# A change to a kernel

A Trainium2 kernel in Tile. Each change is traced through the code before it is run; then its result is given, and at the end why.

## The inputs

From the reference program:

~~~python
kernel_name = 'mk_sandwich_d1_jaxref_r4_4ada02'
~~~

The reference program's inputs, by name, type and shape:

~~~text
L0_attn_x: float32 [2, 2048, 256]
L0_attn_g: float32 [1]
L0_attn_uv_w: float32 [1152, 256]
L0_attn_gamma: float32 [2, 128]
L0_attn_beta: float32 [2, 128]
L0_attn_w_rel: float32 [511]
L0_attn_o_w: float32 [256, 512]
L0_attn_res_scale: float32 [256]
L0_ffn_gate_weight: float32 [32, 256]
L0_ffn_e_score_correction_bias: float32 [32]
L0_ffn_experts_gate_up: float32 [32, 256, 256]
L0_ffn_experts_down: float32 [32, 256, 128]
L0_ffn_shared_gate_w: float32 [256, 256]
L0_ffn_shared_up_w: float32 [256, 256]
L0_ffn_shared_down_w: float32 [256, 256]
~~~

## The kernel

This version passes the check below. Parts that the changes do not touch are left out, as marked.

~~~python
import math
from contextlib import ExitStack
import concourse.bass as bass
import concourse.tile as tile
from concourse import mybir
from concourse.bass import ts, ds
from concourse.masks import make_identity
from concourse._compat import with_exitstack
F32 = mybir.dt.float32
F32R = mybir.dt.float32r
BF16 = mybir.dt.bfloat16
I32 = mybir.dt.int32
AF = mybir.ActivationFunctionType
ALU = mybir.AluOpType
AX = mybir.AxisListType
PSUM = bass.MemoryType.PSUM
DRAM = bass.MemoryType.DRAM
P = 128
B, L, D = 2, 2048, 256
S = 128
E = 2 * D
NT = B * L
BLK = 512
TB = BLK // P
NB = L // BLK
NJ = L // P
NBLK = NT // BLK
DC = D // P
EC = E // P
NEXP, INNER, TOPK = 32, 128, 6
SI = 2 * INNER
# ... lines 32 to 35 left out
TOEP_LEFT = 384
TOEP_I0 = L - BLK
TOEP_COLS = TOEP_LEFT + BLK
TOEP_LEN = TOEP_COLS + P - 1
SENTINEL = -1.0e38
TAKEN = -2.0e38
REGION = NT
CAP = 768
HALF = CAP // 2
HT = HALF // P
EARLY = HALF
OV = 28
OV_LIST = 2 * P
OV_TILES = (REGION - CAP) // P
OV_MAX = 160
# ... lines 51 to 58 stand in the diff
        mybir.DependencyInfo(mybir.DependencyClass.Sync, mybir.DependencyReason.DATA),
        reason=why,
    )
def in_order(tc, later, earlier):
    tc.add_manual_dep(
        later.ins, earlier.ins.name,
        mybir.DependencyInfo(mybir.DependencyClass.NoSync, mybir.DependencyReason.DATA),
        reason="the later one waits for longer",
    )
@with_exitstack
def sandwich_kernel(ctx: ExitStack, tc: tile.TileContext, a):
    nc = tc.nc
    isq = 1.0 / math.sqrt(S)
# ... lines 72 to 80 stand in the diff
    x1_d = [dram.tile([P, TB, D], F32, name=f"x1_d{i}") for i in range(NBLK)]
    xs = dram.tile([NEXP * REGION, ROW], F32, name="xs")
    planes = [dram.tile([NT + CAP, D], F32, name=f"plane{i}") for i in range(2)]
    ov_d = dram.tile([OV_LIST, 4], F32, name="ov_d")
    def x_rows(blk):
        return a["x"][ts(blk, BLK), :].rearrange("(c p) d -> p c d", p=P)
    tctx = ExitStack()
    tok = tctx.enter_context(tc.tile_pool(name="tok", bufs=1, side="right"))
    actx = ExitStack()
    att = actx.enter_context(tc.tile_pool(name="att", bufs=1))
    pctx = ExitStack()
    proj = pctx.enter_context(tc.tile_pool(name="proj", bufs=1, side="right"))
    def x4(name):
        return tok.tile([P, TB, D], F32, tag="x4", bufs=3, name=name)
# ... lines 95 to 100 left out
    def f512(name):
        return proj.tile([P, BLK], F32, tag="f", bufs=7, name=name)
    def split(hi, lo, src, on_act=True):
        if on_act:
            nc.scalar.activation(hi, src, AF.Copy)
        else:
            nc.vector.tensor_copy(hi, src)
        nc.vector.tensor_tensor(lo, src, hi.bitcast(F32), ALU.subtract)
    def load_uv(lo, n, dc):
        raw = f512("w_uv_raw")
        nc.scalar.dma_start(out=raw[:, :n], in_=uv_w[:, dc, lo : lo + n])
        split(w_uv_h[:, dc, lo : lo + n], w_uv_l[:, dc, lo : lo + n], raw[:, :n])
    ident = const.tile([P, P], F32, name="ident")
    make_identity(nc, ident)
    gb_sb = const.tile([P, 8], F32, name="gb_sb")
    nc.sync.dma_start(out=gb_sb, in_=a["gb"])
    g_sb = const.tile([P, 1], F32, name="g_sb")
    nc.sync.dma_start(out=g_sb, in_=a["g"].partition_broadcast(P))
    for dc in range(DC):
        load_uv(2 * E, S, dc)
    for lo in (E, 0):
        for dc in range(DC):
            load_uv(lo, E, dc)
    half_neg = const.tile([P, TB], F32, name="half_neg")
    nc.gpsimd.memset(half_neg, -0.5)
    w_last = const.tile([P, 1], F32, name="w_last")
    nc.sync.dma_start(
        out=w_last, in_=a["w_pad"][TOEP_LEN - 1 : TOEP_LEN].partition_broadcast(P)
    )
    wb = const.tile([P, 1], F32, name="wb")
    nc.vector.tensor_scalar(wb, w_last, isq, None, ALU.mult)
# ... lines 132 to 140 stand in the diff
    base_bc = const.tile([P, NEXP], F32, name="base_bc")
    tokbase = const.tile([P, TB], F32, name="tokbase")
    stage = const.tile([P, TB, ROW], F32, name="stage")
    grp = const.tile([P, TB, NGROUP + 8 - TOPG], F32, name="grp")
    cand = const.tile([P, TB, NEXP + 8 - TOPK], F32, name="cand")
    mask16 = const.tile([P, TB + 1, NEXP], BF16, name="mask16")
    before = const.tile([P, TB + 1, NEXP], BF16, name="before")
    mean1, r1 = {}, {}
    pads = []
    def later_loads():
# ... lines 151 to 154 left out
        for i in range(2):
            raw = f512("w_o_raw").rearrange("p (c n) -> p c n", c=2)
            nc.sync.dma_start(out=raw, in_=o_w[:, ts(i, 2), :])
            split(w_o_h[:, ts(i, 2), :], w_o_l[:, ts(i, 2), :], raw)
        rev = x4("toep_rev").rearrange("p c d -> p (c d)")[:, :TOEP_COLS]
        w_pad = a["w_pad"]
        nc.sync.dma_start(
            out=rev, in_=bass.AP(w_pad.tensor, w_pad.offset, [[1, P], [1, TOEP_COLS]])
        )
        nc.vector.tensor_copy(toep, rev[:, ::-1])
        raw = f512("tri_raw")[:, :P]
        nc.sync.dma_start(out=raw, in_=a["tri"])
        nc.vector.tensor_copy(tri, raw)
# ... lines 168 to 176 left out
        flat = x4("pads").rearrange("p c d -> p (c d)")[:, : HT * ROW]
        pads.append(stage[:, 0:HT, :])
        pads.append(flat.rearrange("p (j r) -> p j r", j=HT))
        nc.vector.memset(pads[1], 0.0)
        for h in range(CAP // HALF):
            nc.sync.dma_start(out=pads[h][:, :, C_TOK : C_TOK + 1], in_=a["dump"][h])
    def init_region(e):
        for h in range(CAP // HALF):
            lo = e * REGION + h * HALF
            nc.sync.dma_start(
                out=xs[lo : lo + HALF, :].rearrange("(p j) r -> p j r", p=P),
                in_=pads[h],
            )
    def init_plane(i, k):
        n = (NT + CAP) // P
        lo, hi = k * n // 4, (k + 1) * n // 4
        nc.sync.dma_start(
            out=planes[i].rearrange("(p c) d -> p c d", p=P)[:, lo:hi, :],
            in_=stage[:, TB - 1 : TB, 0:D].to_broadcast([P, hi - lo, D]),
# ... lines 196 to 203 left out
    def rsqrt(x, tag, pool=small):
# ... lines 205 to 209 left out
        nc.vector.scalar_tensor_tensor(t, x, -0.5, y, ALU.mult, ALU.mult)
        nc.vector.tensor_tensor(t, t, y, ALU.mult)
        r = pool.tile([P, TB], F32, tag=tag, name=f"r_{tag}")
        nc.vector.scalar_tensor_tensor(r, t, 1.5, y, ALU.add, ALU.mult)
        return r
    def rstd(var, tag, pool=small):
        ve = small.tile([P, TB], F32, tag="ve", name=f"ve_{tag}")
        nc.vector.tensor_scalar(ve, var, EPS, None, ALU.add)
        return rsqrt(ve, tag, pool)
    def center_scale(dst, src, mean, r):
        for c in range(TB):
            ins = nc.vector.tensor_scalar(
                dst[:, c, 0:D], src[:, c, :], mean[:, c : c + 1], r[:, c : c + 1],
                ALU.subtract, ALU.mult,
            )
        return ins
    def mm3(out, l, r, first, last):
        lh, ll = l
        rh, rl = r
        nc.tensor.matmul(out, lh, rh, start=first, stop=False)
        nc.tensor.matmul(out, lh, rl, start=False, stop=False)
        nc.tensor.matmul(out, ll, rh, start=False, stop=last)
    kT, vv = {}, {}
    q_first = {}
    def project(b, ib, x_t=None):
        blk = b * NB + ib
        s = {}
        def load():
            if x_t is None:
                s["x"] = x4(f"x_p{blk}")
                nc.sync.dma_start(out=s["x"], in_=x_rows(blk))
            else:
                s["x"] = x_t
            s["ct"] = f512(f"cos{blk}")
            nc.sync.dma_start(out=s["ct"], in_=a["cosT"][:, ts(ib, BLK)])
            s["st"] = f512(f"sin{blk}")
            nc.sync.dma_start(out=s["st"], in_=a["sinT"][:, ts(ib, BLK)])
        def norm():
            xn = s["x"]
            mean, _ = stats(xn, "mv1")
# ... lines 250 to 272 left out
        def transposes():
            s["xh"] = proj.tile([P, DC, BLK], F32R, tag="xTh", name=f"xTh{blk}")
            s["xl"] = proj.tile([P, DC, BLK], F32R, tag="xTl", name=f"xTl{blk}")
            for dc in range(DC):
                pt = bank("M", 2, "pt")
# ... lines 278 to 280 left out
        def x_of(dc, sl=slice(None)):
# ... lines 282 to 319 left out
        def v_part(c):
            if c == 0:
                vv[ib] = (
                    att.tile([P, TB, E], F32R, tag=f"vh{ib}", name=f"vh{blk}"),
                    att.tile([P, TB, E], F32R, tag=f"vl{ib}", name=f"vl{blk}"),
# ... lines 325 to 331 left out
        def u_part(ec):
            pu = bank("M", 2, "pu")
# ... lines 334 to 350 left out
    scatters = []
    def after(blk, gated):
        s = {}
        def load():
            s["x"] = x4(f"x_t{blk}")
            nc.sync.dma_start(out=s["x"], in_=x_rows(blk))
# ... lines 357 to 369 left out
        def out_project(cc):
            po = bank("M", 2, "po").rearrange("p (c d) -> p c d", c=2)
# ... lines 372 to 387 left out
        def ffn_input():
# ... lines 389 to 391 left out
            ins = nc.vector.tensor_scalar(
# ... lines 393 to 395 left out
        def transposes():
            s["hT"] = s["a"].rearrange("p a b -> p (a b)").rearrange("p (c n) -> p c n", c=DC)
            for dc in range(DC):
                pt = bank("M", 2, "pth")
# ... lines 400 to 404 left out
                    nc.vector.tensor_copy(s["hT"][:, dc, :], pt)
            nc.sync.dma_start(out=hT_d[blk], in_=s["hT"])
        def gate():
            pl = bank("M", 2, "pl")[:, : TB * NEXP].rearrange("p (c e) -> p c e", c=TB)
# ... lines 409 to 416 left out
        def route():
            score = s["score"]
            bc = lambda t, shape: t.to_broadcast(shape)
# ... lines 420 to 479 left out
        def ranks():
# ... lines 481 to 498 left out
            slot = tok.tile([P, TB, 8], F32, tag="slot", name="slot")
            for t in range(TB):
                nc.vector.max(out=slot[:, t, :], in_=v[:, t, :])
            s["idx"] = idx = tok.tile([P, TB, 8], I32, tag="idx", bufs=2, name=f"idx{blk}")
            nc.vector.tensor_scalar(idx, slot, 1.0, None, ALU.subtract)
        def dispatch(c):
            for k in range(TOPK):
                ins = nc.gpsimd.indirect_dma_start(
                    out=xs,
                    out_offset=bass.IndirectOffsetOnAxis(ap=s["idx"][:, c, k : k + 1], axis=0),
                    in_=stage[:, c, :], in_offset=None,
                )
                if scatters:
                    tc.declare_no_dep(
                        ins.ins, group="dispatch", reason="each row is written once"
                    )
                tc.add_to_no_dep_group("dispatch", ins.ins)
                scatters.append(ins)
        return [
            load, res, lambda: out_project(0), lambda: out_project(1), x1, ffn_input,
            transposes, gate, route, ranks,
        ] + [(lambda c=c: dispatch(c)) for c in range(TB)]
    def weights_of(ib, q, jt):
        pq = bank("Q", 2, "pq")
        kh, kl = kT[jt // TB]
        sl = ts(jt % TB, P)
        mm3(pq, (kh[:, sl], kl[:, sl]), q, True, True)
        r = att.tile([P, BLK], F32, tag="r", bufs=3, name="r")
        at = ib * BLK - jt * P - TOEP_I0 + TOEP_LEFT
        if at >= 0:
            nc.vector.tensor_tensor(r, pq, toep[:, at : at + BLK], ALU.add)
            nc.scalar.activation(r, r, AF.Relu, scale=isq)
        else:
            nc.scalar.activation(r, pq, AF.Relu, bias=wb, scale=isq)
        nc.scalar.activation(r, r, AF.Square)
        h = att.tile([P, BLK], F32R, tag="rh", bufs=4, name="rh")
        l = att.tile([P, BLK], F32R, tag="rl", bufs=4, name="rl")
        split(h, l, r, on_act=False)
        return h, l
    AHEAD = 3
    for step in project(0, 0, x_first):
        step()
# ... lines 541 to 546 left out
    for blk in range(NBLK):
# ... lines 548 to 550 left out
        u = tok.tile([P, EC, BLK], F32, tag="u", name=f"u{blk}")
        nc.sync.dma_start(out=u, in_=u_d[blk])
        av = [bank("A", 4, f"av{blk}_{ec}") for ec in range(EC)]
        for jt in range(NJ):
# ... lines 555 to 560 left out
            while len(ahead) < min(AHEAD, NJ - jt):
                ahead.append(weights_of(ib, q, jt + len(ahead)))
            kr = ahead.pop(0)
            vh, vl = vv[jt // TB]
            for ec in range(EC):
                mm3(
                    av[ec],
                    (vh[:, jt % TB, ts(ec, P)], vl[:, jt % TB, ts(ec, P)]), kr,
                    jt == 0, jt == NJ - 1,
                )
            if jt == NJ - 4 and blk + 1 < NBLK:
                q_next = q_load(blk + 1) if (blk + 1) % NB else None
            for _ in range(3):
                if inits:
                    inits.pop(0)()
            end = max([t for t, _ in side], default=now)
            share = -(-len(side) // max(1, end - now + 1)) if side else 0
            must = max([0] + [
                -(-sum(1 for t, _ in side if t <= d) // max(1, d - now + 1))
                for d in {t for t, _ in side}
            ])
            for _ in range(min(len(side), max(share, must))):
                side.pop(0)[1]()
            now += 1
        gated = []
        for ec in range(EC):
            nc.vector.tensor_tensor(u[:, ec, :], av[ec], u[:, ec, :], ALU.mult)
        for ec in range(EC):
            h = tok.tile([P, BLK], F32R, tag="gh", bufs=EC, name=f"gh{blk}_{ec}")
            l = tok.tile([P, BLK], F32R, tag="gl", bufs=EC, name=f"gl{blk}_{ec}")
            split(h, l, u[:, ec, :])
            gated.append((h, l))
        side += [(now + 9, f) for f in after(blk, gated)]
        if blk + 1 < NBLK:
            q = q_next if (blk + 1) % NB else None
        if blk == NB:
# ... lines 597 to 602 stand in the diff
    nc = tc.nc
    bank, split, mm3, small, const = v["bank"], v["split"], v["mm3"], v["small"], v["const"]
    xs, planes, ov_d = v["xs"], v["planes"], v["ov_d"]
    hT_d, x1_d, carry, base_bc = v["hT_d"], v["x1_d"], v["carry"], v["base_bc"]
    ident, scatters, last_steps = v["ident"], v["scatters"], v["last_steps"]
    stats, rstd, center_scale = v["stats"], v["rstd"], v["center_scale"]
    wp = ctx.enter_context(tc.tile_pool(name="wp", bufs=2, reuse_waits="tile"))
    mo = ctx.enter_context(tc.tile_pool(name="mo", bufs=2, reuse_waits="tile"))
    kctx = ExitStack()
    keepw = kctx.enter_context(tc.tile_pool(name="keepw", bufs=1, reuse_waits="tile"))
    wts = {}
    def load_weights(e):
        raw = wp.tile([P, 3, D], F32, tag="raw", name=f"wraw{e}")
        nc.sync.dma_start(
            out=raw[:, 0:DC, :], in_=a["e_guT"][e].rearrange("(c p) n -> p c n", p=P)
        )
        nc.sync.dma_start(out=raw[:, DC, :], in_=a["e_dnT"][e])
        if e < KEPT:
# ... lines 621 to 628 stand in the diff
        return w[0][:, dc, sl], w[1][:, dc, sl]
    def w_dn(w):
        return w[0][:, DC, :], w[1][:, DC, :]
    last_group = [[], []]
    group_key = [None, None]
    this_group = [[], []]
    def scatter_add(pl, key, y, idx):
        ins = nc.gpsimd.indirect_dma_start(
            out=planes[pl], out_offset=bass.IndirectOffsetOnAxis(ap=idx, axis=0),
            in_=y, in_offset=None, compute_op=ALU.add,
        )
        if key != group_key[pl]:
            last_group[pl], this_group[pl], group_key[pl] = this_group[pl], [], key
        elif this_group[pl]:
            tc.declare_no_dep(
                ins.ins, group=f"{pl}_{key}", reason="an expert has each token once"
            )
        tc.add_to_no_dep_group(f"{pl}_{key}", ins.ins)
# ... lines 647 to 709 stand in the diff
        n = mo.tile([P, NEXP], F32, tag="l_n", bufs=1, name="l_n")
        nc.vector.tensor_tensor(n, carry, base_bc, ALU.subtract)
        thr = mo.tile([P, T], F32, tag="l_thr", bufs=1, name="l_thr")
        nc.sync.dma_start(out=thr, in_=a["ov_thr"].partition_broadcast(P))
        cmp = mo.tile([P, NEXP, T], F32, tag="l_cmp", bufs=1, name="l_cmp")
        nc.vector.tensor_tensor(
            cmp, n[:, :, None].to_broadcast([P, NEXP, T]),
            thr[:, None, :].to_broadcast([P, NEXP, T]), ALU.is_gt,
        )
        cnt = mo.tile([P, NEXP], F32, tag="l_cnt", bufs=1, name="l_cnt")
        nc.vector.tensor_reduce(cnt, cmp, AX.X, ALU.add)
        inc = [cnt]
        k = 1
        while k < NEXP:
            t = mo.tile([P, NEXP], F32, tag=f"l_inc{k}", bufs=1, name=f"l_inc{k}")
            nc.vector.tensor_copy(t[:, 0:k], inc[-1][:, 0:k])
            nc.vector.tensor_tensor(
                t[:, k:NEXP], inc[-1][:, k:NEXP], inc[-1][:, 0 : NEXP - k], ALU.add
            )
            inc.append(t)
            k *= 2
        upto = inc[-1]
        start = mo.tile([P, NEXP], F32, tag="l_start", bufs=1, name="l_start")
        nc.vector.tensor_tensor(start, upto, cnt, ALU.subtract)
        pos = mo.tile([P, 2], F32, tag="l_pos", bufs=1, name="l_pos")
        nc.sync.dma_start(out=pos, in_=a["ov_pos"])
        eid = mo.tile([P, NEXP], F32, tag="l_eid", bufs=1, name="l_eid")
        nc.sync.dma_start(out=eid, in_=a["ov_eid"].partition_broadcast(P))
        out = mo.tile([P, 2, 4], F32, tag="l_out", bufs=1, name="l_out")
        for c in range(2):
            p_c = pos[:, c : c + 1]
            one = mo.tile([P, NEXP], F32, tag="l_one", name="l_one")
            nc.vector.tensor_scalar(one, start, p_c, None, ALU.is_le)
            two = mo.tile([P, NEXP], F32, tag="l_two", name="l_two")
            nc.vector.tensor_scalar(two, upto, p_c, None, ALU.is_gt)
            nc.vector.tensor_tensor(one, one, two, ALU.mult)
            f = mo.tile([P, 4], F32, tag="l_f", name="l_f")
            for i, src in enumerate((eid, start, n)):
                nc.vector.tensor_tensor(two, one, src, ALU.mult)
                nc.vector.tensor_reduce(f[:, i : i + 1], two, AX.X, ALU.add)
            nc.vector.tensor_reduce(f[:, 3:4], one, AX.X, ALU.add)
            at = mo.tile([P, 3], F32, tag="l_at", name="l_at")
            nc.vector.tensor_tensor(at[:, 0:1], p_c, f[:, 1:2], ALU.subtract)
            nc.vector.tensor_scalar(
                at[:, 0:1], at[:, 0:1], float(P), float(CAP), ALU.mult, ALU.add
            )
            nc.vector.tensor_scalar(at[:, 1:2], f[:, 2:3], float(P), None, ALU.subtract)
            nc.vector.tensor_tensor(at[:, 1:2], at[:, 0:1], at[:, 1:2], ALU.min)
            nc.vector.tensor_tensor(at[:, 2:3], at[:, 0:1], at[:, 1:2], ALU.subtract)
            nc.vector.tensor_scalar(at[:, 2:3], at[:, 2:3], float(P), None, ALU.subtract)
            nc.vector.tensor_tensor(at[:, 1:3], at[:, 1:3], f[:, 3:4].to_broadcast([P, 2]), ALU.mult)
            nc.vector.tensor_copy(out[:, c, 0:1], f[:, 0:1])
            nc.vector.tensor_scalar(
                out[:, c, 1:2], f[:, 0:1], float(REGION), None, ALU.mult
            )
            nc.vector.tensor_tensor(out[:, c, 1:2], out[:, c, 1:2], at[:, 1:2], ALU.add)
            nc.vector.tensor_scalar(out[:, c, 2:3], at[:, 2:3], float(P), None, ALU.add)
            nc.vector.tensor_copy(out[:, c, 3:4], f[:, 3:4])
        nc.sync.dma_start(out=ov_d.rearrange("(c p) k -> p c k", p=P), in_=out)
        total = mo.tile([1, 1], I32, tag="l_total", bufs=1, name="l_total")
        nc.vector.tensor_copy(total, upto[0:1, NEXP - 1 : NEXP])
        lists["eid"], lists["total"] = eid, total
        lists["lane"] = pos[:, 0:1]
        bc = mo.tile([P, OV, 4], F32, tag="l_bc", bufs=1, name="l_bc")
        nc.sync.dma_start(
            out=bc, in_=ov_d[0:OV, :].rearrange("s k -> (s k)").partition_broadcast(P)
        )
# ... lines 777 to 855 stand in the diff
            skip_runtime_bounds_check_because="no input gives more of them",
        )
        with tc.If(total > OV):
            with tc.For_i(OV, total, 1) as i:
                entry = mo.tile([P, 4], F32, tag="entry", bufs=1, name="entry")
                nc.sync.dma_start(
                    out=entry,
                    in_=ov_d[ds(i, 1), :].rearrange("s k -> (s k)").partition_broadcast(P),
# ... lines 864 to 872 stand in the diff
        sh["gl"] = sh["pool"].tile([P, DC, 2 * SI], F32R, tag="sgl", bufs=1, name="sgl")
        sh["dh"] = sh["pool"].tile([P, 2, D], F32R, tag="sdh", bufs=1, name="sdh")
        sh["dl"] = sh["pool"].tile([P, 2, D], F32R, tag="sdl", bufs=1, name="sdl")
        for i, n in enumerate(("s_gateT", "s_upT", "s_dnT")):
            raw = wp.tile([P, 3, D], F32, tag="raw", name=f"sraw{i}")
            nc.sync.dma_start(out=raw[:, 0:2, :], in_=a[n].rearrange("(c p) n -> p c n", p=P))
            if i < 2:
                split(sh["gh"][:, :, ts(i, SI)], sh["gl"][:, :, ts(i, SI)], raw[:, 0:2, :])
            else:
                split(sh["dh"], sh["dl"], raw[:, 0:2, :])
    def shared(blk):
        s = {}
        def load():
            hT = sh["pool"].tile([P, DC, BLK], F32, tag="hT", name=f"hTs{blk}")
            nc.sync.dma_start(out=hT, in_=hT_d[blk])
            s["xh"] = sh["pool"].tile([P, DC, BLK], F32R, tag="sxh", name="sxh")
# ... lines 889 to 895 stand in the diff
                    mm3(
                        p_, (sh["gh"][:, dc, sl], sh["gl"][:, dc, sl]),
                        (s["xh"][:, dc, :], s["xl"][:, dc, :]), dc == 0, dc == DC - 1,
                    )
            hm = sh["pool"].tile([P, BLK], F32, tag="shm", name="shm")
            nc.scalar.activation(hm, pg, AF.Silu)
            nc.vector.tensor_tensor(hm, pu, hm, ALU.mult)
            h = sh["pool"].tile([P, BLK], F32R, tag="shh", bufs=4, name="shh")
            l = sh["pool"].tile([P, BLK], F32R, tag="shl", bufs=4, name="shl")
            split(h, l, hm)
            s[m] = h, l
# ... lines 907 to 913 stand in the diff
                        mm3(
                            po[:, c, :], (s[m][0][:, sl], s[m][1][:, sl]),
                            (sh["dh"][:, m, :], sh["dl"][:, m, :]), m == 0, m == 1,
                        )
                if cc == 0:
                    nc.scalar.activation(acc[:, ts(cc, 2), :], po, AF.Copy)
                else:
                    nc.vector.tensor_copy(acc[:, ts(cc, 2), :], po)
            for pl in range(2):
                ins = nc.gpsimd.dma_start(
                    out=acc,
                    in_=planes[pl][ts(blk, BLK), :].rearrange("(c p) d -> p c d", p=P),
                    accum_op=ALU.add,
                )
                for sc in this_group[pl] + last_group[pl]:
                    sync_dep(tc, ins, sc, "the experts' sums")
            x1 = sh["pool"].tile([P, TB, D], F32, tag="x1", name=f"x1_{blk}")
            nc.sync.dma_start(out=x1, in_=x1_d[blk])
            mean, var = stats(acc, "mvf")
            ve = small.tile([P, TB], F32, tag="ve", name="ve")
            nc.vector.tensor_scalar(ve, var, EPS, None, ALU.add)
            r = small.tile([P, TB], F32, tag="rf", name="rf")
            nc.gpsimd.tensor_tensor(r, ve, v["half_neg"], ALU.pow)
            nmr = small.tile([P, TB], F32, tag="nmr", name="nmr")
            nc.vector.scalar_tensor_tensor(nmr, mean, -1.0, r, ALU.mult, ALU.mult)
            for c in range(TB):
                one = slice(c, c + 1)
                nc.scalar.activation(
                    acc[:, c, :], acc[:, c, :], AF.Identity, bias=nmr[:, one], scale=r[:, one]
                )
            nc.vector.tensor_tensor(acc, acc, x1, ALU.add)
            nc.sync.dma_start(
# ... lines 946 to 1001 stand in the diff
        tc.tile_pool(name="fin", bufs=2, side="right", reuse_waits="tile")
    )
    load_shared()
    sb = [shared(blk) for blk in range(NBLK)]
    sb[0][0]()
    for blk in range(NBLK):
        if blk + 1 < NBLK:
            sb[blk + 1][0]()
        sb[blk][1](0)
        sb[blk][1](1)
        sb[blk][2]()
def kernel(**inputs):
# ... lines 1014 to 1020 left out
    half = S // 2
    freq = np.power(10000.0, np.arange(half, dtype=np.float64) / half).astype(np.float32)
# ... lines 1023 to 1026 left out
    lane = np.arange(P, dtype=np.float32)
    arrays = {
        "x": np.ascontiguousarray(given("L0_attn_x").reshape(NT, D)),
        "g": given("L0_attn_g"),
        "uv_wT": transposed(given("L0_attn_uv_w")),
        "gb": transposed(np.concatenate([gb, np.roll(gb, half, axis=1)], axis=0)),
# ... lines 1033 to 1045 left out
        "base": (np.arange(NEXP) * REGION + 1).astype(np.float32),
        "tokbase": lane[:, None] + P * np.arange(TB, dtype=np.float32)[None, :],
        "dump": (NT + np.arange(CAP, dtype=np.float32)).reshape(CAP // HALF, P, HT, 1),
        "ov_thr": (CAP + P * np.arange(OV_TILES)).astype(np.float32),
        "ov_pos": np.stack([lane, lane + P], axis=1),
# ... lines 1051 to 1061 left out
    args["out"] = nc.dram_tensor("out_0", (NT, D), F32, kind="ExternalOutput").ap()
# ... lines 1063 to 1065 left out
    return r.results[0]["out_0"].reshape(B, L, D)
~~~

## The check

Each version is built for the chip and then run in the instruction-level simulator with its race detector on. The run must end, and the outputs must be finite and agree with the reference within bounds. A version can fail by a data race, a semaphore race, a deadlock, NaN or inf, wrong values, a read of memory that it has not written, or a refusal by the build. The simulator fills memory that was never written with NaN and refuses most reads of bytes that still belong to an earlier tile. Tile gives a tile its slot at its first write; tiles of one tag take their slots in the order in which the code first writes them, while other ready work may be reordered; a deadlock over slots is found when the kernel is built. The race detector takes semaphore waits and drains, with what follows from them, as order. Queue order serves between TensorE's matmuls and transposes, except in the row-tile case below; on another engine it does not order a compute instruction's write after an earlier compute instruction's read, whatever the distance. It also counts as data races, when nothing orders them, two engines on one PSUM bank and 32-partition quadrant, reads included; two matmuls from different row tiles of one tiling mode into one bank and quadrant; and two Pool instructions in which different Q7 cores both read or both write the same 16 partitions, the cores being counted from each operand's start partition. A wait on an engine's compute instruction covers its earlier compute instructions. Most reads of SBUF or PSUM bytes last written under another tensor's name are refused, padding included.

## Change 1, to the kernel above

~~~diff
--- before.py
+++ after.py
@@ -51,8 +51,8 @@
 C_TOK = D
 C_W = D + 1
 ROW = D + 36
-COVER = 14
-KEPT = 7
+COVER = 12
+KEPT = 2
 def sync_dep(tc, later, earlier, why):
     tc.add_manual_dep(
         later.ins, earlier.ins.name,
@@ -72,9 +72,12 @@
     dram = ctx.enter_context(tc.tile_pool(name="dram", bufs=1, space=DRAM))
     const = ctx.enter_context(tc.tile_pool(name="const", bufs=1))
     small = ctx.enter_context(tc.tile_pool(name="small", bufs=3))
-    ps = ctx.enter_context(tc.tile_pool(name="ps", bufs=1, space=PSUM))
+    ps_m = ctx.enter_context(tc.tile_pool(name="ps_m", bufs=1, space=PSUM))
+    psctx = ExitStack()
+    ps_of = {"M": ps_m}
+    ps_of["A"] = ps_of["Q"] = psctx.enter_context(tc.tile_pool(name="ps_a", bufs=1, space=PSUM))
     def bank(tag, bufs, name):
-        return ps.tile([P, BLK], F32, tag=tag, bufs=bufs, name=name)
+        return ps_of[tag].tile([P, BLK], F32, tag=tag, bufs=bufs, name=name)
     q_d = [dram.tile([P, BLK], F32, name=f"q_d{i}") for i in range(NBLK)]
     u_d = [dram.tile([P, EC, BLK], F32, name=f"u_d{i}") for i in range(NBLK)]
     hT_d = [dram.tile([P, DC, BLK], F32, name=f"hT_d{i}") for i in range(NBLK)]
@@ -132,9 +135,9 @@
     rs_bc = const.tile([P, D], F32, name="rs_bc")
     w_gate = const.tile([P, DC, NEXP], F32, name="w_gate")
     bias_bc = const.tile([P, NEXP], F32, name="bias_bc")
-    w_o_h = const.tile([P, EC, D], F32R, name="w_o_h")
-    w_o_l = const.tile([P, EC, D], F32R, name="w_o_l")
-    toep = const.tile([P, TOEP_COLS], F32, name="toep")
+    w_o_h = tok.tile([P, EC, D], F32R, name="w_o_h")
+    w_o_l = tok.tile([P, EC, D], F32R, name="w_o_l")
+    toep = att.tile([P, TOEP_COLS], F32, name="toep")
     tri = const.tile([P, P], BF16, name="tri")
     ones = const.tile([P, P], BF16, name="ones")
     carry = const.tile([P, NEXP], F32, name="carry")
@@ -597,6 +600,10 @@
             pass
     pctx.close()
     actx.close()
+    psctx.close()
+    ps_of["A"] = ps_of["Q"] = ctx.enter_context(
+        tc.tile_pool(name="ps_e", bufs=1, space=PSUM, reuse_waits="tile")
+    )
     last_steps = [f for _, f in side]
     moe(ctx, tc, a, locals())
 def moe(ctx, tc, a, v):
@@ -621,8 +628,8 @@
             h = keepw.tile([P, 3, D], F32R, name=f"wh{e}")
             l = keepw.tile([P, 3, D], F32R, name=f"wl{e}")
         else:
-            h = wp.tile([P, 3, D], F32R, tag="wh", name=f"wh{e}")
-            l = wp.tile([P, 3, D], F32R, tag="wl", name=f"wl{e}")
+            h = wp.tile([P, 3, D], F32R, tag="wh", bufs=6, name=f"wh{e}")
+            l = wp.tile([P, 3, D], F32R, tag="wl", bufs=6, name=f"wl{e}")
         split(h, l, raw)
         wts[e] = h, l
     def w_gu(w, dc, sl):
@@ -647,63 +654,65 @@
         for before in last_group[pl]:
             sync_dep(tc, ins, before, "sums of other experts for the same tokens")
         this_group[pl].append(ins)
-    def load_half(e, hf):
-        xe = mo.tile([P, HT, ROW], F32, tag="xe", bufs=4, name=f"xe{e}_{hf}")
-        region = xs[e * REGION + hf * HALF : e * REGION + (hf + 1) * HALF, :]
-        ins = nc.sync.dma_start(out=xe, in_=region.rearrange("(p j) r -> p j r", p=P))
-        n = (NBLK - (hf == 0 and e < COVER)) * TB * TOPK
-        assert len(scatters) >= n
-        for sc in scatters[n - TB * TOPK : n]:
-            sync_dep(tc, ins, sc, "rows that were dispatched")
-        return xe
-    def half(e, hf):
-        s = {}
-        def load():
-            s["xe"] = load_half(e, hf)
-        def t():
-            xe = s["xe"]
-            s["xh"] = mo.tile([P, DC, HALF], F32R, tag="xh", bufs=3, name="xh")
-            s["xl"] = mo.tile([P, DC, HALF], F32R, tag="xl", bufs=3, name="xl")
+    class Half:
+        def __init__(self, e, hf):
+            self.e, self.hf = e, hf
+        def load(self):
+            e, hf = self.e, self.hf
+            self.xe = mo.tile([P, HT, ROW], F32, tag="xe", bufs=5, name=f"xe{e}_{hf}")
+            region = xs[e * REGION + hf * HALF : e * REGION + (hf + 1) * HALF, :]
+            ins = nc.sync.dma_start(out=self.xe, in_=region.rearrange("(p j) r -> p j r", p=P))
+            n = (NBLK - (hf == 0 and e < COVER)) * TB * TOPK
+            assert len(scatters) >= n
+            for sc in scatters[n - TB * TOPK : n]:
+                sync_dep(tc, ins, sc, "rows that were dispatched")
+        def turn(self):
+            self.xh = mo.tile([P, DC, HALF], F32R, tag="xh", bufs=3, name="xh")
+            self.xl = mo.tile([P, DC, HALF], F32R, tag="xl", bufs=3, name="xl")
             for dc in range(DC):
                 pt = bank("M", 2, "pte")[:, :HALF]
                 for j in range(HT):
-                    nc.tensor.transpose(pt[:, ts(j, P)], xe[:, j, ts(dc, P)], ident)
-                split(s["xh"][:, dc, :], s["xl"][:, dc, :], pt)
-            s["idx"] = mo.tile([P, HT], I32, tag="idx", bufs=8, name="idx_e")
-            nc.vector.tensor_copy(s["idx"], xe[:, :, C_TOK])
-        def g():
-            w = wts[e]
-            pg = bank("A", 4, "pg")[:, :HALF]
-            pu = bank("A", 4, "pu2")[:, :HALF]
+                    nc.tensor.transpose(pt[:, ts(j, P)], self.xe[:, j, ts(dc, P)], ident)
+                split(self.xh[:, dc, :], self.xl[:, dc, :], pt)
+            self.idx = mo.tile([P, HT], I32, tag="idx", bufs=8, name="idx_e")
+            nc.vector.tensor_copy(self.idx, self.xe[:, :, C_TOK])
+        def hidden(self):
+            self.w = w = wts[self.e]
+            pg = bank("A", 3, "pg")[:, :HALF]
+            pu = bank("A", 3, "pu2")[:, :HALF]
             for p_, i in ((pg, 0), (pu, 1)):
                 for dc in range(DC):
                     mm3(
-                        p_, w_gu(w, dc, ts(i, INNER)), (s["xh"][:, dc, :], s["xl"][:, dc, :]),
+                        p_, w_gu(w, dc, ts(i, INNER)), (self.xh[:, dc, :], self.xl[:, dc, :]),
                         dc == 0, dc == DC - 1,
                     )
-            hm = mo.tile([P, HALF], F32, tag="hm", name="hm")
-            nc.scalar.activation(hm, pg, AF.Silu)
-            nc.vector.tensor_tensor(hm, pu, hm, ALU.mult)
-            s["hh"] = mo.tile([P, HALF], F32R, tag="hh", name="hh")
-            s["hl"] = mo.tile([P, HALF], F32R, tag="hl", name="hl")
-            split(s["hh"], s["hl"], hm)
-        def d():
-            w, xe = wts[e], s["xe"]
+            self.hm = mo.tile([P, HALF], F32, tag="hm", name="hm")
+            nc.scalar.activation(self.hm, pg, AF.Silu)
+            self.pu = pu
+        def gated(self):
+            nc.vector.tensor_tensor(self.hm, self.pu, self.hm, ALU.mult)
+        def parts(self):
+            self.hh = mo.tile([P, HALF], F32R, tag="hh", name="hh")
+            self.hl = mo.tile([P, HALF], F32R, tag="hl", name="hl")
+            split(self.hh, self.hl, self.hm)
+        def down(self):
+            self.po = []
             for j in range(HT):
                 if j % 2 == 0:
-                    po = bank("Q", 2, "po_e").rearrange("p (c d) -> p c d", c=2)
+                    po = bank("Q", 3, "po_e").rearrange("p (c d) -> p c d", c=2)
                 mm3(
-                    po[:, j % 2, :], (s["hh"][:, ts(j, P)], s["hl"][:, ts(j, P)]), w_dn(w),
-                    True, True,
-                )
+                    po[:, j % 2, :], (self.hh[:, ts(j, P)], self.hl[:, ts(j, P)]),
+                    w_dn(self.w), True, True,
+                )
+                self.po.append(po[:, j % 2, :])
+        def add(self):
+            e, hf = self.e, self.hf
+            for j in range(HT):
                 y = mo.tile([P, D], F32, tag="y", bufs=8, name="y")
-                wcol = xe[:, j, C_W + e : C_W + e + 1]
-                if True:
-                    nc.scalar.activation(y, po[:, j % 2, :], AF.Copy, scale=wcol)
-                else:
-                    nc.vector.tensor_scalar(y, po[:, j % 2, :], wcol, None, ALU.mult)
-                scatter_add(e % 2, f"{e}_{hf if e < COVER else 0}", y, s["idx"][:, j : j + 1])
-        return load, t, g, d
+                nc.scalar.activation(
+                    y, self.po[j], AF.Copy, scale=self.xe[:, j, C_W + e : C_W + e + 1]
+                )
+                scatter_add(e % 2, f"{e}_{hf if e < COVER else 0}", y, self.idx[:, j : j + 1])
     lists = {}
     def make_list():
         T = OV_TILES + 0
@@ -777,79 +786,76 @@
         ints = mo.tile([1, OV, 2], I32, tag="l_int", bufs=1, name="l_int")
         nc.vector.tensor_copy(ints, bc[0:1, :, 0:2])
         lists["bc"], lists["int"] = bc, ints
-    def one_tile(entry, ints, keep_order=True):
-        s = {}
-        def load():
-            with tc.issue_after(lists["issued"]) if "issued" in lists else ExitStack():
-                e = nc.sync.value_load(ints[:, 0:1], min_val=0, max_val=NEXP - 1)
-                row = nc.sync.value_load(ints[:, 1:2], min_val=0, max_val=NEXP * REGION - P)
-            s["xe"] = mo.tile([P, ROW], F32, tag="xo", name="xo")
-            ins = nc.sync.dma_start(out=s["xe"], in_=xs[ds(row, P), :])
+    class Tile:
+        def __init__(self, entry, ints):
+            self.entry, self.ints = entry, ints
+        def load(self):
+            ints = self.ints
+            e = nc.sync.value_load(ints[:, 0:1], min_val=0, max_val=NEXP - 1)
+            row = nc.sync.value_load(ints[:, 1:2], min_val=0, max_val=NEXP * REGION - P)
+            self.xe = mo.tile([P, ROW], F32, tag="xo", name="xo")
+            ins = nc.sync.dma_start(out=self.xe, in_=xs[ds(row, P), :])
             for sc in scatters[-TB * TOPK :]:
                 sync_dep(tc, ins, sc, "rows that were dispatched")
-            raw = wp.tile([P, 3, D], F32, tag="raw_o", name="wraw_o")
+            self.raw = wp.tile([P, 3, D], F32, tag="raw_o", name="wraw_o")
             nc.sync.dma_start(
-                out=raw[:, 0:DC, :],
+                out=self.raw[:, 0:DC, :],
                 in_=a["e_guT"].rearrange("e (c p) n -> p (e c) n", p=P)[:, ds(e * DC, DC), :],
             )
-            issued = nc.sync.dma_start(
-                out=raw[:, DC, :],
+            nc.sync.dma_start(
+                out=self.raw[:, DC, :],
                 in_=a["e_dnT"].rearrange("e p n -> (e p) n")[ds(e * P, P), :],
             )
-            if keep_order:
-                lists["issued"] = issued.ins
-            s["w"] = (
+        def weights(self):
+            self.w = (
                 wp.tile([P, 3, D], F32R, tag="wh_o", name="wh_o"),
                 wp.tile([P, 3, D], F32R, tag="wl_o", name="wl_o"),
             )
-            split(s["w"][0], s["w"][1], raw)
-        def t():
-            xe = s["xe"]
+            split(self.w[0], self.w[1], self.raw)
+        def turn(self):
+            xe, entry = self.xe, self.entry
             pt = bank("M", 2, "pto")[:, : DC * P].rearrange("p (c n) -> p c n", c=DC)
             for dc in range(DC):
                 nc.tensor.transpose(pt[:, dc, :], xe[:, ts(dc, P)], ident)
-            s["xh"] = mo.tile([P, DC, P], F32R, tag="xh_o", name="xh_o")
-            s["xl"] = mo.tile([P, DC, P], F32R, tag="xl_o", name="xl_o")
-            split(s["xh"], s["xl"], pt)
-            s["idx"] = mo.tile([P, 1], I32, tag="idx_o", name="idx_o")
-            nc.vector.tensor_copy(s["idx"], xe[:, C_TOK : C_TOK + 1])
+            self.xh = mo.tile([P, DC, P], F32R, tag="xh_o", name="xh_o")
+            self.xl = mo.tile([P, DC, P], F32R, tag="xl_o", name="xl_o")
+            split(self.xh, self.xl, pt)
+            self.idx = mo.tile([P, 1], I32, tag="idx_o", bufs=4, name="idx_o")
+            nc.vector.tensor_copy(self.idx, xe[:, C_TOK : C_TOK + 1])
             sel = mo.tile([P, NEXP], F32, tag="sel", name="sel")
             nc.vector.scalar_tensor_tensor(
                 sel, lists["eid"], entry[:, 0:1], xe[:, C_W : C_W + NEXP],
                 ALU.is_equal, ALU.mult,
             )
-            s["wcol"] = mo.tile([P, 2], F32, tag="wcol", name="wcol")
-            nc.vector.tensor_reduce(s["wcol"][:, 0:1], sel, AX.X, ALU.add)
-            nc.vector.tensor_tensor(
-                s["wcol"][:, 1:2], lists["lane"], entry[:, 2:3], ALU.is_ge
-            )
-            nc.vector.tensor_tensor(
-                s["wcol"][:, 0:1], s["wcol"][:, 0:1], s["wcol"][:, 1:2], ALU.mult
-            )
-        def g():
-            pg = bank("A", 4, "pgo")[:, :D]
+            self.col = mo.tile([P, 2], F32, tag="wcol", bufs=4, name="wcol")
+            nc.vector.tensor_reduce(self.col[:, 0:1], sel, AX.X, ALU.add)
+            nc.vector.scalar_tensor_tensor(
+                self.col[:, 1:2], lists["lane"], entry[:, 2:3], self.col[:, 0:1],
+                ALU.is_ge, ALU.mult,
+            )
+        def hidden(self):
+            pg = bank("A", 3, "pgo")[:, :D]
             for dc in range(DC):
                 mm3(
-                    pg, (s["xh"][:, dc, :], s["xl"][:, dc, :]), w_gu(s["w"], dc, slice(None)),
-                    dc == 0, dc == DC - 1,
-                )
-            hm = mo.tile([P, INNER], F32, tag="hm_o", name="hm_o")
-            nc.scalar.activation(hm, pg[:, 0:INNER], AF.Silu)
-            nc.vector.tensor_tensor(hm, pg[:, INNER : 2 * INNER], hm, ALU.mult)
-            s["hm"] = hm
-        def h():
+                    pg, (self.xh[:, dc, :], self.xl[:, dc, :]),
+                    w_gu(self.w, dc, slice(None)), dc == 0, dc == DC - 1,
+                )
+            self.hm = mo.tile([P, INNER], F32, tag="hm_o", name="hm_o")
+            nc.scalar.activation(self.hm, pg[:, 0:INNER], AF.Silu)
+            nc.vector.tensor_tensor(self.hm, pg[:, INNER : 2 * INNER], self.hm, ALU.mult)
+        def parts(self):
             pt = bank("M", 2, "pth_o")[:, :P]
-            nc.tensor.transpose(pt, s["hm"], ident)
-            s["hh"] = mo.tile([P, P], F32R, tag="hh_o", name="hh_o")
-            s["hl"] = mo.tile([P, P], F32R, tag="hl_o", name="hl_o")
-            split(s["hh"], s["hl"], pt)
-        def d(pl, key):
-            po = bank("Q", 2, "po_o")[:, :D]
-            mm3(po, (s["hh"], s["hl"]), w_dn(s["w"]), True, True)
+            nc.tensor.transpose(pt, self.hm, ident)
+            self.hh = mo.tile([P, P], F32R, tag="hh_o", name="hh_o")
+            self.hl = mo.tile([P, P], F32R, tag="hl_o", name="hl_o")
+            split(self.hh, self.hl, pt)
+        def down(self):
+            self.po = bank("Q", 3, "po_o")[:, :D]
+            mm3(self.po, (self.hh, self.hl), w_dn(self.w), True, True)
+        def add(self, pl, key):
             y = mo.tile([P, D], F32, tag="y", bufs=8, name="y_o")
-            nc.vector.tensor_scalar(y, po, s["wcol"][:, 0:1], None, ALU.mult)
-            scatter_add(pl, key, y, s["idx"])
-        return load, t, g, h, d
+            nc.scalar.activation(y, self.po, AF.Copy, scale=self.col[:, 1:2])
+            scatter_add(pl, key, y, self.idx)
     def rest():
         total = nc.values_load(
             lists["total"], min_val=0, max_val=OV_MAX,
@@ -864,9 +870,9 @@
                 )
                 ints = mo.tile([1, 2], I32, tag="entry_i", bufs=1, name="entry_i")
                 nc.vector.tensor_copy(ints, entry[0:1, 0:2])
-                load, t, g, h, d = one_tile(entry, ints, keep_order=False)
-                load(), t(), g(), h()
-                d(0, "rest")
+                t = Tile(entry, ints)
+                t.load(), t.weights(), t.turn(), t.hidden(), t.parts(), t.down()
+                t.add(0, "rest")
     sh = {}
     def load_shared():
         sh["gh"] = sh["pool"].tile([P, DC, 2 * SI], F32R, tag="sgh", bufs=1, name="sgh")
@@ -889,7 +895,7 @@
             s["xl"] = sh["pool"].tile([P, DC, BLK], F32R, tag="sxl", name="sxl")
             split(s["xh"], s["xl"], hT)
         def g(m):
-            pg, pu = bank("A", 4, "pgs"), bank("A", 4, "pus")
+            pg, pu = bank("A", 3, "pgs"), bank("A", 3, "pus")
             for p_, i in ((pg, 0), (pu, 1)):
                 sl = slice(i * SI + m * INNER, i * SI + (m + 1) * INNER)
                 for dc in range(DC):
@@ -907,7 +913,7 @@
         def d():
             acc = sh["pool"].tile([P, TB, D], F32, tag="acc", bufs=3, name=f"acc{blk}")
             for cc in range(TB // 2):
-                po = bank("Q", 2, "po_s").rearrange("p (c d) -> p c d", c=2)
+                po = bank("Q", 3, "po_s").rearrange("p (c d) -> p c d", c=2)
                 for c in range(2):
                     for m in range(2):
                         sl = ts(2 * cc + c, P)
@@ -946,56 +952,72 @@
                 out=a["out"][ts(blk, BLK), :].rearrange("(c p) d -> p c d", p=P), in_=acc
             )
         return load, g, d
-    for e in range(3):
-        load_weights(e)
     units = [(e, 0) for e in range(COVER)] + [(e, 1) for e in range(COVER)]
     units += [(e, hf) for e in range(COVER, NEXP) for hf in range(2)]
-    steps = [half(e, hf) for e, hf in units]
-    for i in range(3):
-        steps[i][0]()
-    steps[0][1]()
-    steps[1][1]()
-    n = len(steps)
-    running, begun = [], []
-    first_ov = COVER + 10
-    made = False
-    for i in range(n + 1):
-        if i < n:
-            e, hf = units[i]
-            if i + 3 < n:
-                e2, hf2 = units[i + 3]
-                if e2 not in wts or (KEPT <= e2 < COVER and hf2):
-                    load_weights(e2)
-                steps[i + 3][0]()
-            if i == 1:
-                while last_steps:
-                    last_steps.pop(0)()
-            if i == COVER:
-                make_list()
-                made = True
-            if i + 2 < n:
-                steps[i + 2][1]()
-            steps[i][2]()
-        if i >= 1:
-            steps[i - 1][3]()
-        if i == first_ov - 1:
-            assert made
-            rest()
-        if made and i > first_ov:
-            tiles_done = len(running)
-            want = min(OV, -(-OV * (i - first_ov) // (n - 6 - first_ov)))
-            while len(running) < want:
-                k = len(running)
-                running.append(list(one_tile(lists["bc"][:, k, :], lists["int"][:, k, :])))
-                begun.append(i)
-            for k, (stages, at) in enumerate(zip(running, begun)):
-                while stages and (len(stages) > 5 - (i - at + 1) or i == n):
-                    f = stages.pop(0)
-                    if not stages:
-                        f((units[min(i, n) - 1][0] + 1) % 2, f"ov{k}")
-                    else:
-                        f()
-    assert len(running) == OV and not any(running)
+    halves = [Half(e, hf) for e, hf in units]
+    n = len(halves)
+    listed = COVER + 3
+    first = listed + 3
+    begin = {}
+    for k in range(OV):
+        begin[first + k * (n - 2 - first) // OV] = k
+    assert len(begin) == OV
+    tiles = []
+    def at(seq, i):
+        return seq[i] if 0 <= i < len(seq) else None
+    def load_for(i):
+        h = at(halves, i)
+        if h:
+            if h.e not in wts or (KEPT <= h.e < COVER and h.hf):
+                load_weights(h.e)
+            h.load()
+    def step(i):
+        tile_at = lambda j: tiles[begin[j]] if j in begin else None
+        if (h := at(halves, i - 1)):
+            h.parts()
+        if (h := at(halves, i - 2)):
+            h.add()
+        if (t := tile_at(i - 4)):
+            pl = (units[min(n - 1, i - 2)][0] + 1) % 2
+            t.add(pl, f"ov{begin[i - 4]}")
+        if (h := at(halves, i + 2)):
+            h.turn()
+        if (h := at(halves, i)):
+            h.hidden()
+        if (t := tile_at(i)):
+            t.turn()
+        if (t := tile_at(i - 2)):
+            t.parts()
+        if (h := at(halves, i)):
+            h.gated()
+        if (t := tile_at(i - 1)):
+            t.hidden()
+        if (h := at(halves, i - 1)):
+            h.down()
+        if (t := tile_at(i - 3)):
+            t.down()
+        load_for(i + 4)
+        if (i + 2) in begin:
+            k = begin[i + 2]
+            tiles.append(Tile(lists["bc"][:, k, :], lists["int"][:, k, :]))
+            tiles[k].load()
+        if (t := tile_at(i + 1)):
+            t.weights()
+    engines = {x.engine for x in (nc.tensor, nc.scalar, nc.vector, nc.sync)}
+    for i in range(4):
+        load_for(i)
+    while last_steps:
+        last_steps.pop(0)()
+    with tc.manual_schedule(engines=engines):
+        halves[0].turn()
+        halves[1].turn()
+        for i in range(listed):
+            step(i)
+    make_list()
+    rest()
+    with tc.manual_schedule(engines=engines):
+        for i in range(listed, n + 5):
+            step(i)
     kctx.close()
     v["tctx"].close()
     sh["pool"] = ctx.enter_context(
~~~

### Trace

**Step 1, the diff hunk by hunk.**
- Constants: COVER 14 to 12, KEPT 7 to 2.
- PSUM: `ps` becomes `ps_m` (tag M), plus `ps_a` (tags A and Q) under `psctx`.
- `w_o_h` and `w_o_l` move to `tok`, `toep` moves to `att`.
- `psctx.close()` and `ps_e` for A/Q in the expert phase.
- `wh`/`wl`: bufs=6.
- `half` becomes class `Half`: `xe` bufs=5, A 3 and Q 3 banks; the product and split become separate stages.
- `one_tile` becomes class `Tile`: `idx_o` and `wcol` get bufs=4, the mask is fused, the scaling moves to ScalarE; `wh_o`, `wl_o`, `xo`, `raw_o` stay at the pool's 2.
- `rest` uses `Tile`; `shared` uses A 3 and Q 3.
- Driver: `step(i)` under `tc.manual_schedule(engines=engines)` in two blocks, with `make_list()` and `rest()` between them.

**Step 2, PSUM.** Attention phase: M 2, A 4 and Q 2 make 8 banks. Expert phase: M 2, A 3 and Q 3 make 8 again. `ps_e` opens after `psctx.close()`, and the closure `bank` looks up `ps_of[tag]` at each call, so moe receives the new pool. The printed leftover steps in `last_steps` use M (`out_project`, `transposes`, `gate`). The space holds.

**Step 3, moved constants.** `tok` and `att` are entered before the hunk that allocates the three tiles. `w_o` is used by `out_project`, part of which sits in `last_steps`; those run before `v["tctx"].close()`. `toep` is read only in `weights_of`, which ends before `actx.close()`. Writers remain `later_loads`, under the same names.

**Step 4, operands of the Tile class.** `self.col[:, 0:1]` is written by the reduce, then `scalar_tensor_tensor` computes (lane >= entry) * col0 into `col[:, 1:2]`. `add` reads `col[:, 1:2]`. The value is the former product. ScalarE may read PSUM `po` and take a [P,1] scale. In `load`, `e` and `row` come from `ints`, as before; `issue_after` is dropped, while SP is now among the ordered engines.

**Step 5, Half tags in steady state.** Does each tag have slots enough for in-order engines?
- `xh`, 3: turn(i+2) at step i takes the slot of i-1, whose hidden was at step i-1. Closed.
- Q: half down at step i+1 takes two banks (HT = 3) and a tile takes one; all are drained by `add` early in the next step, before `down`. Closed.
- A: two banks plus one tile bank, drained within the step. Closed.
- `wh`, 6: the load for i+4 may replace i-2, whose down was at step i-1. Closed.
- Reloaded weights for e = 2..11 in the second pass: `self.w = w = wts[self.e]` is taken at hidden, so down keeps the right pair.

**Step 6, `xe` with 5 slots.** load(i+4) at step i takes the slot of half i-1. That half's last read is `scale=self.xe[...]` in `add`, at step i+1. So the SP DMA in step i waits for ScalarE in step i+1. Inside one block, does ScalarE get there? `load_weights` precedes `h.load` in `load_for`, so the weight DMA that ScalarE's split needs is ahead of the blocked DMA. Half i-1's down lies in step i. Nothing before `add(i-1)` needs xe(i+4). Inside one block this stalls only SP for a while.

**Step 7, `xe` across the block boundary.** listed = 12 + 3 = 15, so the first block ends with step 14. There `load_for(18)` writes xe number 18, which takes the slot of number 13. Step 14 adds half 12 only (`at(halves, i - 2)`). Half 13 is added at step 15, inside the second block. Between them stands `rest()`, with `tc.If(total > OV)` and `tc.For_i`, which are scheduled as a discrete unit. The DMA of xe18, before the If, needs a release by an activation after the If. SP would have to pass the blocked DMA to reach `rest`'s `entry` load and the branch; under a manual order including SP it does not. Whether the builder would move that DMA over the If is not shown, but the first block names SP as kept in order. This is a cycle: xe18 load, add(13), the If, xe18 load.

**Step 8, tile schedule by hand.** n = 64, first = 18, and begin = 18 + k*44//28 gives 18, 19, 21, 22, 24, 25, 27, 29. For a tile begun at b: load at b-2, weights at b-1 (`tile_at(i + 1)`, the end of the step), turn b, hidden b+1, parts b+2, down b+3, add b+4.
- `xo`, 2: tile 2 loads at step 19, tile 0 turned at 18. Closed.
- `raw_o`: load b-2, split b-1. Closed.
- `idx_o` and `wcol`, 4: tile 4 turns at 24, tile 0 added at 22. Closed.
- `hh_o`, `hm_o`, `xh_o`: each lives one step. Closed.

**Step 9, `wh_o` with 2 slots.** Tile 0 (b=18) writes `wh_o` at step 17, tile 1 (b=19) at step 18, tile 2 (b=21) at step 20. Tile 2 takes the slot of tile 0. Tile 0's last reader is `mm3(self.po, (self.hh, self.hl), w_dn(self.w), ...)` in down, at step 21. So at the end of step 20, ScalarE's `nc.scalar.activation(hi, src, AF.Copy)` into `wh_o` waits for a TensorE matmul of step 21. Can TensorE reach it? In step 21 its order is turn(23), hidden(21), tile turn(21), tile parts(19), half down(20), tile down(18). Half down(20) reads `self.hh`, written by `h.parts()` at the head of step 21 on ScalarE, behind the blocked activation. The tile turn also needs a third M bank in that step, released by ScalarE's split of turn(23), behind the same activation. The cycle closes: ScalarE weights of tile 2, TensorE down of tile 0, TensorE down of half 20, ScalarE parts of half 20, ScalarE weights of tile 2. Only reordering on ScalarE or TensorE could break it, and both are in `engines`. The middle pairs 22/19 and 24/21 repeat it.

**Step 10, the remaining places.** The scatter groups still take dependencies through `last_group`, and a tile goes to the plane opposite half i-2's. The scatter count at the first load is 7*24 = 168 with `last_steps` pending, as the assert requires; hf=1 loads begin at step 8, after all dispatches. `make_list` comes before any `lists[...]` use, and tiles start loading at step 16. No wrong value or race is seen here.

**Step 11, weighing.** Two slot cycles stand: xe18 across the If, and `wh_o` at steps 20/21. The second follows purely from fixed per-engine order and two slots. Both would be found while the kernel is built, before any run, so no fault of the run can come first. The forecast is a deadlock; what remains uncertain is only how strictly the manual schedule holds the engines' order.

Verdict before the run: it deadlocks (chance of passing: 6 in 100).

### Result

The version deadlocked.

~~~text
DeadlockException: Deadlock detected!
Tile sxh_13851 (needed by I-13853, InstActivation from kernel.py::108) is waiting for a slot of tag 'sxh' (without tag= or offset=, a tile's tag is its name) of pool 'fin' (bufs=2); all of that tag's slots are held by sxh_13742, sxh_13748.
Tile x1_2_14031 (needed by I-14032, InstDMACopy from kernel.py::937) is waiting for a slot of tag 'x1' of pool 'fin' (bufs=2); all of that tag's slots are held by x1_0_13825, x1_1_13928.
Tile hTs4_14055 (needed by I-14056, InstDMACopy from kernel.py::893) is waiting for a slot of tag 'hT' of pool 'fin' (bufs=2); all of that tag's slots are held by hTs2_13849, hTs3_13952.
Tile xe12_0_9066 (needed by I-9067, InstDMACopy from kernel.py::664) is waiting for a slot of tag 'xe' of pool 'mo' (bufs=5); all of that tag's slots are held by xe10_1_8855, xe11_1_8955, xe7_1_8575, xe8_1_8647, xe9_1_8742.
Tile pto_9146 (needed by I-9147, InstMatmult from kernel.py::819) is waiting for a slot of tag 'M' of pool 'ps_m' (bufs=2); all of that tag's slots are held by pte_9116, pte_9122.
Tile wh_o_9091 (needed by I-9093, InstActivation from kernel.py::108) is waiting for a slot of tag 'wh_o' (without tag= or offset=, a tile's tag is its name) of pool 'wp' (bufs=2); all of that tag's slots are held by wh_o_8767, wh_o_8857.
If the tiles on a line above must be live at the same time, raise bufs= for their tag or give some of them another tag.
  line 1085, in kernel: with tile.TileContext(nc) as tc:
~~~

## Trying a fix

Step 9 found it: `wh_o_9091` is tile 2's split at step 20; `wh_o_8767` and `wh_o_8857` are tiles 0 and 1; `pto_9146` and `xe12_0_9066` are stuck behind it. Splitting one step later, after `down`, needs no third buffer and still precedes `hidden`.

~~~diff
--- before.py
+++ after.py
@@ -1002,5 +1002,5 @@
             tiles.append(Tile(lists["bc"][:, k, :], lists["int"][:, k, :]))
             tiles[k].load()
-        if (t := tile_at(i + 1)):
+        if (t := tile_at(i)):
             t.weights()
     engines = {x.engine for x in (nc.tensor, nc.scalar, nc.vector, nc.sync)}
~~~

A tile's weights now come at the end of step b, and the tile two before it has its `down` by then, since begins two apart differ by at least 3. `raw_o` is reloaded no earlier than step b+1, so two slots still serve. No space is added. The `fin` lines look like followers of the stall. Remaining risk: a race, a later cycle or wrong values in the large rewrite that the deadlock hid. Chance of passing: 72 in 100.

The patched version passed the check.

The run confirms that writing the weights under `tile_at(i)` is enough, with two slots each for `wh_o` and `wl_o`; it does not show how far apart the engines may drift, and the version was not run on a chip. The patch cures the fault for the check and adds no dependency. It gives up one step of lead between a tile's weight split and its `hidden`. No other printed place needed mending.

## Why change 1 failed

Under a manual order, a write that reuses a slot must not stand ahead of the old tile's last read when that read, through the other engines, needs work queued behind the write. The name `manual_schedule` suggests that each engine keeps code order inside the block; the message fits that, and the patch, which only moves the split later in that order, bears it out for this cycle. Before the change no such block existed, so other ready work could be reordered past a waiting split; the old `load` also split the weights under the pool's two slots. In the patched version, with the begins of tiles two apart differing by at least 3 steps, the old tile's `down` at b + 3 falls no later than the step of the reusing split, and stands before it where the two share a step.

On a chip. The build stops while the instructions are being ordered, so no program exists and nothing reaches a chip.

The trace in hindsight. The forecast was right, and step 9 decided it. Step 7 is false: "This is a cycle: xe18 load, add(13), the If, xe18 load." Half 18 is not among the waiters, and the patched version keeps five `xe` slots, the load before the If and half 13's `add` after it, and it builds. That step was a guess about the builder. Step 11's "Two slot cycles stand" falls with it: one stands. Step 3's reader of `w_o` lies in left-out lines. Step 11's doubt about strict engine order is settled as far as this cycle needs.

To carry over. When a software pipeline is put under a manual engine order, compare for each tag the step and position of the write that reuses a slot with those of the old tile's last read, using the closest starts; a reusing write placed earlier than that read can close a cycle.
